# A change to a kernel

A Trainium2 kernel in Tile. Each change is traced through the code before it is run; then its result is given, and at the end why.

## The inputs

From the reference program:

~~~python
kernel_name = 'mk_adaln_attn_ffn_d1_seqx_r4_95f5b3'
~~~

The reference program's inputs, by name, type and shape:

~~~text
x: float32 [64, 64, 256]
condB_deltat: float32 [64]
itok_B_0_2: int32 [64]
L0_cond_amplitudes: float32 [64]
L0_cond_frequencies: float32 [64]
L0_attn_W_qkv: float32 [768, 256]
L0_attn_W_o: float32 [256, 256]
L0_attn_log_gamma: float32 [16]
L0_cond2_W1: float32 [256, 64]
L0_cond2_b1: float32 [64]
L0_cond2_v: float32 [64]
L0_ffn_clip_x: float32 [1]
L0_ffn_clip_down: float32 [1]
L0_ffn_w_gate: float32 [704, 256]
L0_ffn_w_up: float32 [704, 256]
L0_ffn_w_down: float32 [256, 704]
~~~

## The kernel

This version passes the check below. Parts that the changes do not touch are left out, as marked.

~~~python
import math
from contextlib import ExitStack
import concourse.bass as bass
import concourse.tile as tile
from concourse import mybir, bass_isa
from concourse.masks import make_identity
from concourse._compat import with_exitstack
F32 = mybir.dt.float32
BF16 = mybir.dt.bfloat16
I32 = mybir.dt.int32
I8 = mybir.dt.int8
I16 = mybir.dt.int16
AF = mybir.ActivationFunctionType
ALU = mybir.AluOpType
AX = mybir.AxisListType
P = 128
NEG = -1e30
QMAX = 127.0
LN_EPS = 1e-5
MAGIC = 12582912.0
@with_exitstack
def adaln_attn_ffn(
# ... lines 23 to 25 left out
    delta: bass.AP,
    itok: bass.AP,
    amp: bass.AP,
    freq: bass.AP,
    w_qkv: bass.AP,
    w_o: bass.AP,
    log_gamma: bass.AP,
    w1: bass.AP,
    b1: bass.AP,
# ... lines 35 to 41 left out
):
    nc = tc.nc
    B, S, D = x.shape
    NH = log_gamma.shape[0]
    E = D // NH
    A = w1.shape[1]
    FF = w_gate.shape[0]
    assert (S, D, E, A) == (64, 256, 16, 64)
    NT = B * S
    NN = NT // P
    GT = 4
    GW = GT * P
    GB = GW // S
    NG = NN // GT
    NPR = NH // 2
    NC = (FF + P - 1) // P
    LAST = FF - (NC - 1) * P
    xt = x.rearrange("b s d -> (b s) d").rearrange("(g t p) d -> g p t d", t=GT, p=P)
    ot = out.rearrange("b s d -> (b s) d").rearrange("(g t p) d -> g p t d", t=GT, p=P)
    const = ctx.enter_context(tc.tile_pool(name="const", bufs=1))
    big = ctx.enter_context(tc.tile_pool(name="big", bufs=1))
    xg = [
        const.tile([P, GT, D], F32, tag=f"x{g}", name=f"x{g}") for g in range(NG)
    ]
    def c32(name, *free):
        return const.tile([P, *free], F32, name=name)
    ident, identb = c32("ident", P), const.tile([P, P], BF16, name="identb")
    w1s, b1s, vb = c32("w1s", 2, A), c32("b1s", 1), c32("vb", P)
    clips, csig = c32("clips", 2), c32("csig", 2)
    hm = c32("hm", 2)
    pre, post, cloze = c32("pre", S), c32("post", S), c32("cloze", S)
    cs, sel, cnt = c32("cs", 2, NN), c32("sel", 3, NN), c32("cnt", NN)
    gam = c32("gam", 4, 2, 2 * S)
    wqT, wkT, wvT, woT = (c32(n, 2, D) for n in ("wqT", "wkT", "wvT", "woT"))
    wgT = const.tile([P, 2, FF], BF16, name="wgT")
    wuT = const.tile([P, 2, FF], BF16, name="wuT")
    wdT = const.tile([P, NC + 1, D], BF16, name="wdT")
    wscale = const.tile([P, 2, NC], F32, name="wscale")
    wdq = const.tile([P, 2, (NC + 1) * P], BF16, name="wdq")
    sd = const.tile([P, 2], F32, name="sd")
    dsc = const.tile([P, D], F32, name="dsc")
    def act_scale(cols, k, scale, inv, pt):
        mx = const.tile([P, 1], F32, name=f"mx{k}")
        nc.vector.tensor_reduce(mx, cols, AX.X, ALU.max)
        allmx = const.tile([P, 1], F32, name=f"allmx{k}")
        nc.tensor.transpose(pt, mx.to_broadcast([P, P]), ident)
        nc.vector.tensor_reduce(allmx, pt, AX.X, ALU.max)
        nc.vector.tensor_scalar(
            scale, allmx, csig[:, k : k + 1], 1.0 / QMAX, ALU.mult, ALU.mult
        )
        nc.vector.reciprocal(inv, scale)
    def busy(dst, n):
        for _ in range(n):
            nc.tensor.matmul(
                dst, wgT[:, 0, 0:P], wgT[:, 0, 0 : dst.shape[-1]], start=True, stop=True
            )
    with ExitStack() as actx:
        pool = actx.enter_context(tc.tile_pool(name="att", bufs=2))
        ps = actx.enter_context(
            tc.tile_pool(name="att_ps", bufs=4, space=bass.MemoryType.PSUM)
        )
        ps_sc = actx.enter_context(
            tc.tile_pool(name="att_sc", bufs=4, space=bass.MemoryType.PSUM)
# ... lines 105 to 115 left out
        pool_a = big.tile([P, 5, 2, GW], F32, tag="last", name="pooled_a")
        pool_b = big.tile([P, NG - 5, 2, GW], F32, name="pooled_b")
        pooled = [pool_a[:, g] if g < 5 else pool_b[:, g - 5] for g in range(NG)]
        xam = big.tile([P, 2 * NG + 2], F32, name="xam")
        spare = [False]
        def bank(name):
            if spare[0]:
                t = ps_sc.tile([P, 2, 2, 2 * S], F32, tag="sc", name=name)
                return t.rearrange("p i f c -> p (i f c)")
            return ps.tile([P, 512], F32, tag="bank", name=name)
        T = {}
        def scale_ys(g):
            if g == 0:
                ys = pool.tile([P, GT, D], F32, tag="ys", name="ys_0", bufs=1)
                for t in range(GT):
                    nc.scalar.activation(
                        ys[:, t], xg[0][:, t], AF.Copy, scale=cs[:, 1, t : t + 1]
                    )
                T["ys", g] = ys
                return
            tn = slice(g * GT, (g + 1) * GT)
            ys = pool.tile([P, GT, D], F32, tag="ys", name=f"ys_{g}", bufs=1)
            nc.gpsimd.tensor_tensor(
                ys, xg[g], cs[:, 1, tn].unsqueeze(2).to_broadcast([P, GT, D]), ALU.mult
            )
            T["ys", g] = ys
        def rotate(g, ts=range(GT)):
            xs, ys = xg[g], T["ys", g]
            if ts[0] == 0:
                xr = pool.tile([P, GT, D], F32, tag="xr", name=f"xr_{g}", bufs=1)
                T["xr", g] = xr
            else:
                xr = T["xr", g]
            if ts[-1] == GT - 1:
                del T["ys", g]
            for t in ts:
                c = cs[:, 0, g * GT + t : g * GT + t + 1]
                nc.vector.scalar_tensor_tensor(
                    xr[:, t, 0:P], xs[:, t, 0:P], c, ys[:, t, P:D], ALU.mult, ALU.subtract
                )
                nc.vector.scalar_tensor_tensor(
                    xr[:, t, P:D], xs[:, t, P:D], c, ys[:, t, 0:P], ALU.mult, ALU.add
                )
        def transposed_pair(g, u):
            dst = pool.tile([P, 2, GW], F32, tag="xT", name=f"x2T_{g}_{u}")
            pt = bank(f"px2T_{g}_{u}")
            for kc in range(2):
                for k in range(2):
                    nc.tensor.transpose(
                        pt[:, (2 * kc + k) * P : (2 * kc + k + 1) * P],
                        xg[g][:, 2 * u + k, kc * P : (kc + 1) * P],
# ... lines 167 to 173 left out
        def transposed(src, g, name):
            dst = pool.tile([P, 2, GW], F32, tag="xT", name=f"{name}_{g}")
            for kc in range(2):
                pt = bank(f"p{name}_{g}_{kc}")
                for t in range(GT):
                    nc.tensor.transpose(
                        pt[:, t * P : (t + 1) * P], src[:, t, kc * P : (kc + 1) * P], ident
                    )
                nc.scalar.copy(dst[:, kc, :], pt)
            return dst
        def by_token(g, r, w, name, between=None):
            xT = T["xT", g]
            pk = bank(f"{name}_{g}_{r}")
            for i in range(2):
                t = 2 * r + i
                for kc in range(2):
                    nc.tensor.matmul(
                        pk[:, i * D : (i + 1) * D],
                        xT[:, kc, t * P : (t + 1) * P],
                        w[:, kc, :],
                        start=(kc == 0),
                        stop=(kc == 1),
                    )
                if i == 0 and between:
                    between()
            return pk
        def keys(g, first=None, between=None):
            ssq = pool.tile([P, GT * NH], F32, tag="ssq", name=f"ssq_{g}")
            pks = []
            for r in range(2):
                pk = first if r == 0 and first else by_token(g, r, wkT, "pk")
                sq = pool.tile([P, 512], F32, tag="sq", name=f"sq_{g}_{r}")
                nc.scalar.activation(sq, pk, AF.Square)
                nc.vector.tensor_reduce(
                    ssq[:, r * 2 * NH : (r + 1) * 2 * NH],
                    sq.rearrange("p (h e) -> p h e", e=E),
                    AX.X,
                    ALU.add,
                )
                pks.append(pk)
                if r == 0 and between:
                    between()
            T["pk", g] = pks, ssq
        lneps = const.tile([P, 1], F32, name="lneps")
        def key_root(g):
            root = pool.tile([P, GT * NH], F32, tag="root", name=f"root_{g}")
            nc.scalar.activation(root, T["pk", g][1], AF.Sqrt, scale=1.0 / E, bias=lneps)
            T["root", g] = root
        def key_norm(g):
            pks, ssq = T.pop(("pk", g))
            var = pool.tile([P, GT * NH], F32, tag="var", name=f"var_{g}")
            nc.vector.tensor_scalar(var, ssq, 1.0 / E, LN_EPS, ALU.mult, ALU.add)
            root = T.pop(("root", g))
            r0 = pool.tile([P, GT * NH], F32, tag="r0", name=f"r0_{g}")
            nc.vector.reciprocal(r0, root)
            r1 = pool.tile([P, GT * NH], F32, tag="r1", name=f"r1_{g}")
            nc.vector.tensor_mul(r1, r0, r0)
            nc.vector.tensor_mul(r1, r1, var)
            nc.vector.tensor_scalar(r1, r1, -0.5, 1.5, ALU.mult, ALU.add)
            nc.vector.tensor_mul(r1, r1, r0)
            kn = pool.tile([P, GT, D], F32, tag="kn", name=f"kn_{g}", bufs=1)
            for r in range(2):
                nc.vector.tensor_tensor(
                    kn[:, 2 * r : 2 * r + 2, :].rearrange("p t (h e) -> p (t h) e", e=E),
                    pks[r].rearrange("p (h e) -> p h e", e=E),
                    r1[:, r * 2 * NH : (r + 1) * 2 * NH]
                    .unsqueeze(2)
                    .to_broadcast([P, 2 * NH, E]),
                    ALU.mult,
                )
            T["kn", g] = kn
        def keys_transposed(g):
            kn = T.pop(("kn", g))
            kT = pool.tile([P, 2, GW], F32, tag="kT", name=f"kT_{g}")
            for hf in range(2):
                pt = bank(f"pkT_{g}_{hf}")
                for t in range(GT):
                    nc.tensor.transpose(
                        pt[:, t * P : (t + 1) * P], kn[:, t, hf * P : (hf + 1) * P], ident
                    )
                nc.scalar.copy(kT[:, hf, :], pt)
            T["kT", g] = kT
        def queries(g):
            xT = T["xT", g]
            qbd = pool.tile([P, 2, GB, 2, S], F32, tag="qbd", name=f"qbd_{g}")
            for hf in range(2):
                pq = bank(f"pq_{g}_{hf}")
                for kc in range(2):
                    nc.tensor.matmul(
                        pq,
                        wqT[:, kc, hf * P : (hf + 1) * P],
# ... lines 265 to 268 left out
                for k in range(2):
                    nc.scalar.activation(
                        qbd[:, hf, :, k, :],
                        pq.rearrange("p (b s) -> p b s", s=S),
                        AF.Copy,
                        scale=hm[:, k : k + 1],
                    )
            T["qbd", g] = qbd
        def values(g):
            v = pool.tile([P, GT, D], F32, tag="v", name=f"v_{g}")
            for r in range(2):
                pv = by_token(g, r, wvT, "pv")
                nc.scalar.copy(
                    v[:, 2 * r : 2 * r + 2, :].rearrange("p t d -> p (t d)"), pv
                )
            T["v", g] = v
            del T["xT", g]
        def scores(g, r):
            qbd, kT = T["qbd", g], T["kT", g]
            banks = [
                ps_sc.tile([P, 2, 2, 2 * S], F32, tag="sc", name=f"psc_{g}_{r}_{p}")
                for p in range(4)
            ]
            for i in range(2):
                for hf in range(2):
                    for p in range(4):
                        rows = slice(32 * p, 32 * p + 32)
                        for k in range(2):
                            b = 4 * r + 2 * i + k
                            nc.tensor.matmul(
                                banks[p][k * S : (k + 1) * S, i, hf, :],
                                kT[rows, hf, b * S : (b + 1) * S],
                                qbd[rows, hf, b].rearrange("p k t -> p (k t)"),
                                start=True,
                                stop=True,
                            )
            T["psc", g, r] = banks
        def decay(g, r, on_pool=()):
            banks = T.pop(("psc", g, r))
            at = pool.tile([P, 4, 2, 2, 2, S], F32, tag="at", name=f"at_{g}_{r}")
            for p in range(4):
                dst = at[:, p].rearrange("p i f k t -> p i (f k t)")
                scores = banks[p].rearrange("p i f c -> p i (f c)")
                by = (
                    gam[:, p]
                    .rearrange("p f c -> p (f c)")
                    .unsqueeze(1)
                    .to_broadcast([P, 2, 4 * S])
                )
                if p in on_pool:
                    nc.scalar.copy(dst, scores)
                    nc.gpsimd.tensor_tensor(dst, dst, by, ALU.mult)
                else:
                    nc.vector.tensor_tensor(dst, scores, by, ALU.mult)
            T["at", g, r] = at
        def weighted(g, r):
# ... lines 325 to 329 left out
            for i in range(2):
                for hf in range(2):
                    for p in range(4):
                        for k in range(2):
                            half = slice(k * S, (k + 1) * S)
                            pair = hf * 4 + p
                            nc.tensor.matmul(
                                pys[k][32 * p : 32 * p + 32, i, hf, :],
                                v[half, 2 * r + i, pair * 2 * E : (pair + 1) * 2 * E],
# ... lines 339 to 343 left out
        def diagonal(g, r):
            pys = T.pop(("py", g, r))
            yT = pool.tile([P, 2, 2, 2, S], F32, tag="yT", name=f"yT_{g}_{r}")
            for k in range(2):
                y = yT.rearrange("p i f k t -> p (i f) k t")[:, :, k, :]
                q = pys[k].rearrange("p i f c -> p (i f) c")
                nc.scalar.activation(y, q[:, :, 0:S], AF.Copy, scale=hm[:, 0:1])
                nc.vector.scalar_tensor_tensor(
                    y, q[:, :, S : 2 * S], hm[:, 1:2], y, ALU.mult, ALU.add
                )
            T["yT", g, r] = yT
        def output(g, r):
            yT = T.pop(("yT", g, r))
            po = bank(f"po_{g}_{r}")
            for i in range(2):
                for hf in range(2):
                    nc.tensor.matmul(
                        po[:, i * D : (i + 1) * D],
                        yT[:, i, hf].rearrange("p k t -> p (k t)"),
# ... lines 363 to 367 left out
        def residual(g, r):
            xr = xg[g][:, 2 * r : 2 * r + 2, :].rearrange("p t d -> p (t d)")
            nc.vector.tensor_tensor(xr, T.pop(("po", g, r)), xr, ALU.add)
            if r and g < NG // 2:
                nc.sync.dma_start(out=ot[g], in_=xg[g])
        def mask_bias(g):
            tn = slice(g * GT, (g + 1) * GT)
            bias = pool.tile([P, GT, S], F32, tag="bias", name=f"bias_{g}")
            tmp = pool.tile([P, GT, S], F32, tag="biast", name=f"biast_{g}", bufs=1)
            for i, m in enumerate((pre, post, cloze)):
                dst = bias if i == 0 else tmp
                nc.gpsimd.tensor_tensor(
                    dst,
                    m.unsqueeze(1).to_broadcast([P, GT, S]),
                    sel[:, i, tn].unsqueeze(2).to_broadcast([P, GT, S]),
                    ALU.mult,
                )
                if i:
                    nc.gpsimd.tensor_tensor(bias, bias, tmp, ALU.add)
            T["bias", g] = bias
        both = (0, 1)
        def span(us):
            return slice(us[0], us[-1] + 1), slice(2 * us[0], 2 * us[-1] + 2)
        def hidden(g, us=both):
            pu, _ = span(us)
            pa = bank(f"pa_{g}_{us[0]}")[:, 0 : len(us) * P]
            x2v = T.pop(("x2T", g, us)).rearrange("p c (u k l) -> p c k u l", k=2, l=P)
            for kc in range(2):
                for k in range(2):
                    nc.tensor.matmul(
                        pa[k * A : (k + 1) * A, :],
                        w1s[:, kc, :],
# ... lines 400 to 403 left out
            th = pool.tile([P, 2 * P], F32, tag="th", name=f"th_{g}_{us[0]}")
# ... lines 405 to 407 left out
        def token_scores(g, us=both):
            psr = bank(f"psr_{g}_{us[0]}")[:, 0 : len(us) * P]
            nc.tensor.matmul(psr, vb, T.pop(("th", g, us)), start=True, stop=True)
            T["psr", g, us] = psr
        def token_scores_by_pair(g):
            psr = bank(f"psr_{g}")[:, 0 : 2 * P]
            for u in both:
                nc.tensor.matmul(
                    psr[:, u * P : (u + 1) * P],
                    vb,
                    T.pop(("th", g, (u,))),
                    start=True,
                    stop=True,
                )
            T["psr", g, both] = psr
        def softmax_shift(g, us=both, by=nc.vector):
# ... lines 424 to 426 left out
            if ms is None:
                ms = pool.tile([P, GT, S], F32, tag="ms", name=f"ms_{g}")
                T["ms", g] = ms
            ms = ms[:, pt]
            nc.vector.tensor_tensor(
                ms,
                T.pop(("psr", g, us)).rearrange("p (t l) -> p t l", l=S),
                T["bias", g][:, pt],
                ALU.add,
            )
            mx = pool.tile([P, GT], F32, tag="mx", name=f"mx_{g}_{us[0]}")[:, 0:n]
            nc.vector.tensor_reduce(mx, ms, AX.X, ALU.max)
            by.tensor_tensor(
                ms, ms, mx.unsqueeze(2).to_broadcast([P, n, S]), ALU.subtract
            )
        def softmax_power(g, us=both):
            ms = T["ms", g][:, span(us)[1]]
            nc.scalar.activation(ms, ms, AF.Exp)
        def softmax_exp(g, us=both):
            softmax_shift(g, us)
            softmax_power(g, us)
        def softmax_div(g, us=both, by=nc.vector):
# ... lines 449 to 451 left out
            ssum = pool.tile([P, GT], F32, tag="ssum", name=f"ssum_{g}_{us[0]}")[:, 0:n]
            nc.vector.tensor_reduce(ssum, ms, AX.X, ALU.add)
            rs = pool.tile([P, GT], F32, tag="rs", name=f"rs_{g}_{us[0]}")[:, 0:n]
            c = g * GT + 2 * us[0]
            nc.vector.tensor_mul(rs, ssum, cnt[:, c : c + n])
            nc.vector.reciprocal(rs, rs)
            by.tensor_tensor(
                ms, ms, rs.unsqueeze(2).to_broadcast([P, n, S]), ALU.mult
            )
        def weights_transposed(g, us=both, by_act=False):
# ... lines 462 to 464 left out
            for i, u in enumerate(us):
                nc.tensor.transpose(pp[:, i * P : (i + 1) * P], msv[:, u, :], ident)
            pT = pool.tile([P, GT, S], F32, tag="pT", name=f"pT_{g}_{us[0]}")
            pTv = pT[:, pt].rearrange("p t j -> p (t j)")
# ... lines 469 to 473 left out
        def pooling(g, us=both, kcs=(0, 1)):
# ... lines 475 to 482 left out
            for kc in kcs:
                for t in range(2 * us[0], 2 * us[-1] + 2):
                    for dh in range(2):
                        cols = slice(kc * P + dh * 64, kc * P + (dh + 1) * 64)
                        for k in range(2):
                            half = slice(k * S, (k + 1) * S)
                            nc.tensor.matmul(
                                pls[k][dh * 64 : (dh + 1) * 64, kc, t, :],
                                xs[half, t, cols],
# ... lines 492 to 495 left out
        def pooling_half(g, kc):
# ... lines 497 to 503 left out
            for t in range(GT):
                for dh in range(2):
                    cols = slice(kc * P + dh * 64, kc * P + (dh + 1) * 64)
                    for k in range(2):
                        half = slice(k * S, (k + 1) * S)
                        nc.tensor.matmul(
                            pls[k][dh * 64 : (dh + 1) * 64, t, :],
                            xs[half, t, cols],
# ... lines 512 to 516 left out
        def maxima_half(g, kc):
            for k in range(2):
                col = 2 * g + k if kc == 0 else 2 * NG + k
                nc.vector.tensor_reduce(
                    xam[:, col : col + 1],
                    T["plh", g, kc][k],
                    AX.XY,
                    ALU.max,
                    apply_absolute_value=True,
                )
        def copies_half(g, kc):
            pv = pooled[g].rearrange("p c (t k j) -> p c t k j", k=2, j=S)
            for k in range(2):
                nc.scalar.copy(pv[:, kc, :, k, :], T["plh", g, kc][k])
        def pooled_copies(g, us=both, ks=(0, 1)):
            pls, pt = T["pl", g, us], span(us)[1]
            pv = pooled[g].rearrange("p c (t k j) -> p c t k j", k=2, j=S)
            for k in ks:
                nc.scalar.copy(pv[:, :, pt, k, :], pls[k][:, :, pt])
        def pooled_maxima(g, us=both, from_copies=False):
            pls, pt = T["pl", g, us], span(us)[1]
            pv = pooled[g].rearrange("p c (t k j) -> p c t k j", k=2, j=S)
            for k in range(2):
                col = 2 * g + k if us[0] == 0 else 2 * NG + k
                nc.vector.tensor_reduce(
                    xam[:, col : col + 1],
                    pv[:, :, pt, k, :] if from_copies else pls[k][:, :, pt],
                    AX.XYZ,
                    ALU.max,
                    apply_absolute_value=True,
                )
        def pooling_out(g, us=both):
            pooled_copies(g, us)
            pooled_maxima(g, us, from_copies=True)
            del T["pl", g, us]
        with tc.tile_pool(name="prep", bufs=1) as prep:
            V = nc.vector
            def p32(name, *free):
                return prep.tile([P, *free], F32, name=name)
            lgb = p32("lgb", NH)
            row3 = prep.tile([1, 3, S], F32, name="row3")
            assert B == S
            tib = prep.tile([P, B], I32, name="tib")
            wq_nat, wo_nat = p32("wq_nat", 6, D), p32("wo_nat", 2, D)
            v1s = p32("v1s", 1)
            wqv = w_qkv.rearrange("(c p) d -> p c d", p=P)
            nc.scalar.dma_start(out=row3[:, 0], in_=delta.unsqueeze(0))
            nc.sync.dma_start(out=row3[:, 1], in_=freq.unsqueeze(0))
            nc.scalar.dma_start(out=row3[:, 2], in_=amp.unsqueeze(0))
            nc.sync.dma_start(out=xg[0][:, 0:2], in_=xt[0][:, 0:2])
            for c in (0, 2, 4):
                nc.sync.dma_start(out=wq_nat[:, c : c + 2, :], in_=wqv[:, c : c + 2, :])
                if c == 2:
                    nc.sync.dma_start(out=xg[0][:, 2:4], in_=xt[0][:, 2:4])
            nc.sync.dma_start(out=wo_nat, in_=w_o.rearrange("(c p) d -> p c d", p=P))
            nc.sync.dma_start(out=tib, in_=itok.partition_broadcast(P))
            nc.sync.dma_start(out=xg[1], in_=xt[1])
            nc.sync.dma_start(out=w1s, in_=w1.rearrange("(c p) a -> p c a", p=P))
            for k in range(2):
                rows = slice(k * A, (k + 1) * A)
                nc.sync.dma_start(out=b1s[rows], in_=b1.rearrange("(a o) -> a o", o=1))
                nc.sync.dma_start(out=v1s[rows], in_=v1.rearrange("(a o) -> a o", o=1))
            nc.sync.dma_start(out=clips[:, 0:1], in_=clip_x.partition_broadcast(P))
            nc.sync.dma_start(out=clips[:, 1:2], in_=clip_down.partition_broadcast(P))
            for g in range(2, NG):
                nc.sync.dma_start(out=xg[g], in_=xt[g])
            ones, col, sq32 = p32("ones", P), p32("col", P), p32("sq32", 32)
            row, tok = p32("row", 1), p32("tok", 1)
            V.memset(ones, 1.0)
            idle = bank("idle_0")
            def idle_0(n):
                for _ in range(n):
                    nc.tensor.matmul(idle[:, 0:P], ones, ones, start=True, stop=True)
            idle_0(3)
            rows_f, rows_a = bank("rows_f"), bank("rows_a")
            for i, rows in ((1, rows_f), (2, rows_a)):
                for k in range(2):
                    half = rows[k * S : (k + 1) * S]
                    dl = row3[:, 0].rearrange("o (n k) -> o k n", k=2)[:, k]
                    for dst, col_of, row_of in (
                        (half[:, 1 : 1 + NN], ones[0:1, 0:S], dl),
                        (half[:, 0:1], row3[:, i], ones[0:1, 0:1]),
                    ):
                        nc.tensor.matmul(dst, col_of, row_of, start=True, stop=True)
            idle_0(2)
            V.tensor_tensor_scan(col, ones, ones, -1.0, ALU.mult, ALU.add)
            V.transpose(sq32, col[:, 0:32])
            for k in range(P // 32):
                rows = slice(32 * k, 32 * (k + 1))
                V.tensor_scalar_add(row[rows], sq32[rows, 0:1], 32.0 * k)
            V.tensor_scalar(ident, col, row, None, ALU.is_equal)
            V.memset(lneps, LN_EPS)
            halfpi = p32("halfpi", 1)
            V.memset(halfpi, math.pi / 2.0)
            center, cb, rb = p32("center", P), p32("cb", P), p32("rb", 1)
            def block(dst, src):
                V.tensor_scalar(
                    dst, src, -(E - 1) / 2.0, 1.0 / E, ALU.add, ALU.mult
                )
                V.tensor_scalar(dst, dst, MAGIC, MAGIC, ALU.add, ALU.subtract)
            block(cb, col)
            nc.scalar.preload_act_table_set("natural_log_exp_and_others")
            nc.scalar.dma_start(out=lgb, in_=log_gamma.partition_broadcast(P))
            ang, turns, aabs = (p32(n, NN) for n in ("ang", "turns", "aabs"))
            lna, adt, sc = p32("lna", 1), p32("adt", NN), p32("sc", 2, NN)
            nc.scalar.activation(lna, rows_a[:, 0:1], AF.Ln)
            nc.scalar.activation(adt, rows_a[:, 1 : 1 + NN], AF.Exp, scale=lna)
            V.tensor_scalar_mul(ang, rows_f[:, 1 : 1 + NN], rows_f[:, 0:1])
            V.tensor_scalar(turns, ang, 1.0 / (2.0 * math.pi), MAGIC, ALU.mult, ALU.add)
            V.tensor_scalar_sub(turns, turns, MAGIC)
            c1 = 6.28125
            c2 = math.floor((2.0 * math.pi - c1) * 2.0**21) / 2.0**21
            c3 = 2.0 * math.pi - c1 - c2
            for part in (c1, c2, c3):
                V.scalar_tensor_tensor(ang, turns, -part, ang, ALU.mult, ALU.add)
            lim = 3.1415925
            V.tensor_scalar(ang, ang, lim, -lim, ALU.min, ALU.max)
            V.scalar_tensor_tensor(aabs, ang, -1.0, ang, ALU.mult, ALU.max)
            nc.scalar.activation(sc[:, 1, :], ang, AF.Sin)
            nc.scalar.activation(sc[:, 0, :], aabs, AF.Sin, bias=halfpi, scale=-1.0)
            block(rb, row)
            V.tensor_scalar(cb, cb, rb, 1.0 / E, ALU.is_equal, ALU.mult)
            V.tensor_sub(center, ident, cb)
            for k in (1, 0):
                V.tensor_mul(cs[:, k, :], sc[:, k, :], adt)
            def turn(dst, src, by, c):
                pt = bank(f"pw_{dst.name}")
                for kc in range(2):
                    for i in range(2):
                        nc.tensor.matmul(
                            pt[:, kc * D + i * P : kc * D + (i + 1) * P],
                            src[:, c + i, kc * P : (kc + 1) * P],
                            by,
                            start=True,
                            stop=True,
                        )
                return dst.rearrange("p c d -> p (c d)"), pt
            def turned(*args):
                spare[0] = True
                w, pt = turn(*args)
                spare[0] = False
                return w, pt
            def first_transposed(u):
                pt = bank(f"pxT_0_{u}")
                for kc in range(2):
                    for k in range(2):
                        nc.tensor.transpose(
                            pt[:, (2 * kc + k) * P : (2 * kc + k + 1) * P],
                            xr0[:, 2 * u + k, kc * P : (kc + 1) * P],
                            ident,
                        )
                nc.scalar.copy(
                    T["xT", 0][:, :, u * 2 * P : (u + 1) * 2 * P],
                    pt.rearrange("p (c l) -> p c l", c=2),
                )
            scale_ys(0)
            w, pt = turned(wqT, wq_nat, ident, 0)
            wk, ptk = turned(wkT, wq_nat, center, 2)
            rotate(0, range(2))
            gneg, gexp, gln, lgam = (
                p32(n, NH) for n in ("gneg", "gexp", "gln", "lgam")
            )
            V.scalar_tensor_tensor(gneg, lgb, -1.0, lgb, ALU.mult, ALU.min)
            for k in range(2):
                rows = slice(k * S, (k + 1) * S)
                V.tensor_scalar_add(tok[rows], row[rows], -float(k * S))
            V.tensor_copy(wk, ptk)
            rotate(0, range(2, GT))
            xr0 = T.pop(("xr", 0))
            T["xT", 0] = pool.tile([P, 2, GW], F32, tag="xT", name="xT_0")
            first_transposed(0)
            idle_0(1)
            nc.scalar.preload_act_table_set("natural_log_exp_and_others")
            nc.scalar.activation(gexp, gneg, AF.Exp)
            nc.scalar.activation(gln, gexp, AF.Ln, bias=1.0)
            pk0 = by_token(0, 0, wkT, "pk", lambda: first_transposed(1))
            V.tensor_copy(w, pt)
            V.tensor_scalar(hm[:, 0:1], sq32[:, 0:1], float(E), None, ALU.is_lt)
            V.tensor_scalar(hm[:, 1:2], hm[:, 0:1], -1.0, 1.0, ALU.mult, ALU.add)
            lag, npre = p32("lag", S), p32("npre", 2)
            V.tensor_scalar(lag, col[:, 0:S], tok, 0.0, ALU.subtract, ALU.max)
            V.scalar_tensor_tensor(lgam, lgb, 0.0, gln, ALU.min, ALU.subtract)
            for hf in range(2):
                V.tensor_tensor(
                    gam[:, :, hf, :].rearrange("p a (k t) -> p a k t", k=2),
                    lag.unsqueeze(1).unsqueeze(1).to_broadcast([P, 4, 2, S]),
                    lgam[:, hf * NPR : (hf + 1) * NPR]
                    .rearrange("p (a k) -> p a k", k=2)
                    .unsqueeze(3)
                    .to_broadcast([P, 4, 2, S]),
                    ALU.mult,
                )
            scale_ys(1)
            def powers_masks():
                nc.scalar.activation(gam, gam, AF.Exp)
                for k in range(2):
                    gk = gam[k * S : (k + 1) * S].rearrange("p a b (k t) -> p (a b k) t", k=2)
                    nc.gpsimd.affine_select(
                        out=gk, in_=gk, compare_op=ALU.is_ge, fill=0.0, base=0,
                        pattern=[[0, NH], [1, S]], channel_multiplier=-1,
                    )
                for m, op in ((pre, ALU.is_gt), (post, ALU.is_lt), (cloze, ALU.is_equal)):
                    V.tensor_scalar(m, col[:, 0:S], tok, NEG, op, ALU.mult)
                V.tensor_scalar_add(npre[:, 0:1], tok, 1.0)
                V.tensor_scalar(npre[:, 1:2], tok, -1.0, float(S), ALU.mult, ALU.add)
                V.tensor_copy(identb, ident)
                V.memset(vb, 0.0)
            keys(0, pk0, powers_masks)
            tf = p32("tf", NN)
            for k in range(2):
                rows = slice(k * S, (k + 1) * S)
                V.tensor_copy(
                    tf[rows].rearrange("p (u k) -> p u k", k=2),
                    tib[rows].rearrange("p (u c k) -> p u c k", c=2, k=2)[:, :, k, :],
                )
            V.tensor_single_scalar(sel[:, 0, :], tf, 0.0, ALU.is_equal)
            V.tensor_single_scalar(sel[:, 1, :], tf, 1.0, ALU.is_equal)
            V.tensor_add(sel[:, 2, :], sel[:, 0, :], sel[:, 1, :])
            w, pt = turned(wvT, wq_nat, ident, 4)
            nc.scalar.copy(w, pt)
            key_root(0)
            queries(0)
            w, pt = turned(woT, wo_nat, ident, 0)
            key_norm(0)
            for k in range(2):
                half = slice(k * A, (k + 1) * A)
                V.tensor_scalar_mul(vb[half, half], ones[half, half], v1s[half])
            V.tensor_copy(w, pt)
            V.tensor_scalar(sel[:, 2, :], sel[:, 2, :], -1.0, 1.0, ALU.mult, ALU.add)
            V.tensor_scalar_mul(cnt, sel[:, 2, :], float(S - 1))
            for k in range(2):
                V.scalar_tensor_tensor(
                    cnt, sel[:, k, :], npre[:, k : k + 1], cnt, ALU.mult, ALU.add
                )
            rotate(1)
            scale_ys(2)
            values(0)
            keys_transposed(0)
        wprep = actx.enter_context(tc.tile_pool(name="wprep", bufs=1))
        full = (NC - 1) * P
        wnat, wint = [], []
        for j, w in enumerate((w_gate, w_up)):
            nat = wprep.tile([P, NC, D], F32, name=f"wnat_{j}")
            nc.sync.dma_start(
                out=nat[:, 0 : NC - 1, :],
                in_=w[0:full, :].rearrange("(c p) d -> p c d", p=P),
            )
            for k in range(2):
                nc.sync.dma_start(
                    out=nat[k * LAST : (k + 1) * LAST, NC - 1, :], in_=w[full:, :]
                )
            wnat.append(nat)
        nat = wprep.tile([P, 2, FF], F32, name="wnat_d")
        nc.sync.dma_start(out=nat, in_=w_down.rearrange("(c p) i -> p c i", p=P))
        wnat.append(nat)
        wscales = [wscale[:, 0, :], wscale[:, 1, :], sd]
        winv = wprep.tile([P, 3, NC], F32, name="winv")
        w8 = [
            wprep.tile(list(nat.shape), I8, tag="w8", name=f"w8_{j}")
            for j, nat in enumerate(wnat)
        ]
        def weight_scale(j):
            n = NC if j < 2 else 2
            sc = wscales[j]
            nc.vector.tensor_reduce(
                sc, wnat[j], AX.X, ALU.max, apply_absolute_value=True
            )
            nc.vector.tensor_scalar_mul(sc, sc, 1.0 / QMAX)
            nc.vector.reciprocal(winv[:, j, :n], sc)
        def weight_round(j):
            for i in range(NC if j < 2 else 2):
                nc.scalar.activation(
                    w8[j][:, i, :], wnat[j][:, i, :], AF.Copy, scale=winv[:, j, i : i + 1]
                )
        def weight_widen(j):
            if j < 2:
                q = wprep.tile([P, NC, D], BF16, tag="wq", name=f"wq_{j}")
                nc.vector.tensor_copy(q, w8[j])
            else:
                q = wdq
                nc.vector.tensor_copy(q[:, :, 0:FF], w8[j])
                nc.vector.memset(q[:, :, FF : FF + P], 0.0)
                nc.vector.tensor_copy(q[:, :, FF + P :], q[:, :, full:FF])
            wint.append(q)
        def weight_transpose(j):
            q = wint[j]
            for c in range(NC):
                n = P if c < NC - 1 else LAST
                nc.sync.dma_start_transpose(
                    out=(wgT, wuT)[j][:, :, c * P : c * P + n], in_=q[:n, c, :]
                )
        for step in range(1, NG):
# ... lines 809 to 816 left out
            if p + 1 < NG:
                rotate(p + 1)
                if p + 2 < NG:
                    scale_ys(p + 2)
# ... lines 821 to 905 left out
        warm = const.tile([P, 1], F32, name="warm")
        nc.scalar.activation(warm, hm[:, 0:1], AF.Silu)
        pooled_maxima(q)
        pooling_half(a, 0)
# ... lines 910 to 922 left out
        sx = const.tile([P, 1], F32, name="sx")
        rx = const.tile([P, 1], F32, name="rx")
        act_scale(xam, 0, sx, rx, pmx0)
        busy(idle, 6)
    with ExitStack() as fctx:
        fp = fctx.enter_context(tc.tile_pool(name="ffn", bufs=1))
        assert 2 * LAST == P
        NP = NG // 2
        NF = 2 * (NC - 1)
        ps_f = ctx.enter_context(ExitStack())
        fw = ps_f.enter_context(tc.tile_pool(name="ffnw", bufs=2))
        ps_g = ps_f.enter_context(
            tc.tile_pool(name="ps_g", bufs=2, space=bass.MemoryType.PSUM)
        )
        xq = fp.tile([P, 2, NT], BF16, name="xq")
        hT = [
            (fp if j < NP - 1 else big).tile(
# ... lines 940 to 943 left out
        ham = fp.tile([P, NP * NC + 1], F32, name="ham")
# ... lines 945 to 955 left out
        wsx = fp.tile([P, 2, NC], F32, name="wsx")
        def to_int16(dst, src, inv, by_dve=False):
            if by_dve:
                nc.vector.tensor_scalar_mul(dst.bitcast(I16), src, inv)
            else:
                nc.scalar.activation(dst.bitcast(I16), src, AF.Copy, scale=inv)
        def clipped(dst):
            nc.vector.tensor_scalar(
                dst, dst.bitcast(I16), QMAX, -QMAX - 1.0, ALU.min, ALU.max
            )
        def integers(dst, src, inv, by_dve=False):
            to_int16(dst, src, inv, by_dve)
            clipped(dst)
        def first_tokens(g, kc):
            return xq[:, kc, g * GW : (g + 1) * GW], pooled[g][:, kc]
# ... lines 971 to 976 left out
        CHUNKS = (
# ... lines 978 to 985 left out
        STEPS = """
# ... lines 987 to 996 left out
        def step(what, i):
            if what == "t":
                x8s[i] = fw.tile([P, 2, GW], I8, tag="x8", name=f"x8_{i}")
# ... lines 1000 to 1005 left out
            wide = c < NC - 1
            ns = slice(ks[0], ks[-1] + 1) if wide else slice(0, 1)
            if what in "gu":
                w = wgT if what == "g" else wuT
                dst = ps_g.tile([P, 2, GW], F32, tag=f"p{what}", name=f"p{what}_{i}")
                for kc in range(2):
                    for k in ks:
                        g = 2 * j + k
                        nc.tensor.matmul(
                            dst[:, k, :] if wide else dst[k * LAST : (k + 1) * LAST, 0, :],
                            w[:, kc, c * P : min((c + 1) * P, FF)],
                            xq[:, kc, g * GW : (g + 1) * GW],
                            start=(kc == 0),
# ... lines 1019 to 1021 left out
            elif what == "s":
                gates[i] = fw.tile([P, 2, GW], F32, tag="gate", name=f"gate_{i}", bufs=3)
# ... lines 1024 to 1027 left out
            elif what == "c":
                ups[i] = fw.tile([P, 2, GW], F32, tag="up", name=f"up_{i}")
# ... lines 1030 to 1032 left out
            elif what == "p":
                hs[i] = hT[j][:, 2 * c + ns.start : 2 * c + ns.stop, :]
                if on_pool:
                    nc.gpsimd.tensor_tensor(hs[i], gates.pop(i), ups.pop(i), ALU.mult)
                else:
                    nc.vector.scalar_tensor_tensor(
                        hs[i], pgu.pop(("u", i)), wsx[:, 1, c : c + 1], gates.pop(i),
                        ALU.mult, ALU.mult,
                    )
            else:
                nc.vector.tensor_reduce(
                    ham[:, i : i + 1], hs.pop(i), AX.XY, ALU.max, apply_absolute_value=True
                )
        for s in STEPS.split():
            step(s[0], int(s[1:]))
        assert not (pgu or gates or ups or x8s or hs)
        for hc in range(2):
            pw = ps_g.tile([P, 2, 2 * GW], BF16, tag="pg", name=f"pwd_{hc}")
            for c in range(NC + 1):
                nc.tensor.transpose(
                    pw[:, 0, c * P : (c + 1) * P], wdq[:, hc, c * P : (c + 1) * P], identb
                )
# ... lines 1055 to 1058 left out
        pd = ps_g.tile([P, 2, GW], F32, tag="pu", name="pd")
        for hc in range(2):
            nc.tensor.transpose(
                pd[:, 0, hc * P : (hc + 1) * P],
                sd[:, hc : hc + 1].to_broadcast([P, P]),
# ... lines 1064 to 1066 left out
        idle = ps_g.tile([P, 2, GW], F32, tag="pg", name="idle")
        busy(idle[:, 0, :], 4)
        ps_f.close()
        fw = fctx.enter_context(tc.tile_pool(name="ffnd", bufs=2))
        ps_d = fctx.enter_context(
            tc.tile_pool(name="ps_d", bufs=4, space=bass.MemoryType.PSUM)
        )
        sh = fp.tile([P, 1], F32, name="sh")
        rh = fp.tile([P, 1], F32, name="rh")
        pmx = ps_d.tile([P, P], F32, tag="pmx", name="pmx_1", bufs=1)
        act_scale(ham[:, 0:nham], 1, sh, rh, pmx)
        busy(ps_d.tile([P, GW], F32, tag="idle", name="idle_f", bufs=1), 8)
        hq = {}
        def quantize(g):
            j, k = divmod(g, 2)
            if k == 0:
                hq[j] = fw.tile([P, NF + 1, GW], BF16, tag="hq", name=f"hq_{j}")
            rows = slice(k, NF + 1 - k, 2)
            at = 0
            for n in (1, 1, 2) if g == 0 else (2, 2) if g == NG - 1 else (4,):
                cols = slice(at * P, (at + n) * P)
                at += n
                dst, h = hq[j][:, rows, cols], hT[j][:, rows, cols]
                if g == NG - 1:
                    h8 = fw.tile([P, NC - 1, 2 * P], I8, tag="h8", name=f"h8_{at}", bufs=1)
# ... lines 1092 to 1100 left out
        def down(g):
# ... lines 1102 to 1105 left out
            for r in range(2):
                tiles = slice(2 * r, 2 * r + 2)
                for n in (1, 1) if g == NG - 1 and r else (2,):
                    pdn = ps_d.tile([P, n, D], F32, tag="pdn", name=f"pdn_{g}_{at}")
                    for i in range(n):
                        tok = slice((at + i) * P, (at + i + 1) * P)
                        for c in range(NC):
                            last = c == NC - 1
                            nc.tensor.matmul(
                                pdn[:, i, :],
                                hq[j][:, NF if last else 2 * c + k, tok],
                                wdT[:, c + k if last else c, :],
                                start=(c == 0),
                                stop=(c == NC - 1),
                            )
                    some = slice(at, at + n)
                    at += n
                    y, by = (
                        (res[:, some], nc.gpsimd) if g < NG - 1 else (pdn, nc.vector)
                    )
                    nc.vector.tensor_tensor(
                        y, pdn, dsc.unsqueeze(1).to_broadcast([P, n, D]), ALU.mult
                    )
                    if plain:
                        xr = xg[g][:, some, :]
                        by.tensor_tensor(xr, y, xr, ALU.add)
                        nc.sync.dma_start(out=ot[g][:, some, :], in_=xr)
            if not plain:
                nc.gpsimd.dma_start(out=ot[g], in_=res, accum_op=ALU.add)
        for g in range(NG + 1):
            if g < NG:
# ... lines 1137 to 1142 left out
_INS = [
# ... lines 1144 to 1160 left out
def kernel(**inputs):
# ... lines 1162 to 1166 left out
    for name in _INS:
        a = _np.ascontiguousarray(inputs[name])
        arrays[f"in_{name}_dram"] = a
        args.append(
            nc.dram_tensor(
# ... lines 1172 to 1175 left out
    args.append(nc.dram_tensor("out_0_dram", shape, F32, kind="ExternalOutput").ap())
# ... lines 1177 to 1181 left out
~~~

## The check

Each version is built for the chip and then run in the instruction-level simulator with its race detector on. The run must end, and the outputs must be finite and agree with the reference within bounds. A version can fail by a data race, a semaphore race, a deadlock, NaN or inf, wrong values, a read of memory that it has not written, or a refusal by the build. The simulator fills memory that was never written with NaN and refuses most reads of bytes that still belong to an earlier tile. Tile gives a tile its slot at its first write; tiles of one tag take their slots in the order in which the code first writes them, while other ready work may be reordered; a deadlock over slots is found when the kernel is built.

## Change 1, to the kernel above

~~~diff
--- before.py
+++ after.py
@@ -553,23 +553,25 @@
             V = nc.vector
             def p32(name, *free):
                 return prep.tile([P, *free], F32, name=name)
-            lgb = p32("lgb", NH)
+            lmin, lgr = p32("lmin", NH), prep.tile([1, NH], F32, name="lgr")
             row3 = prep.tile([1, 3, S], F32, name="row3")
             assert B == S
-            tib = prep.tile([P, B], I32, name="tib")
+            tir = prep.tile([1, B], I32, name="tir")
+            tfr = prep.tile([1, B], F32, name="tfr")
             wq_nat, wo_nat = p32("wq_nat", 6, D), p32("wo_nat", 2, D)
             v1s = p32("v1s", 1)
             wqv = w_qkv.rearrange("(c p) d -> p c d", p=P)
             nc.scalar.dma_start(out=row3[:, 0], in_=delta.unsqueeze(0))
             nc.sync.dma_start(out=row3[:, 1], in_=freq.unsqueeze(0))
             nc.scalar.dma_start(out=row3[:, 2], in_=amp.unsqueeze(0))
+            nc.scalar.dma_start(out=lgr, in_=log_gamma.unsqueeze(0))
             nc.sync.dma_start(out=xg[0][:, 0:2], in_=xt[0][:, 0:2])
             for c in (0, 2, 4):
                 nc.sync.dma_start(out=wq_nat[:, c : c + 2, :], in_=wqv[:, c : c + 2, :])
                 if c == 2:
                     nc.sync.dma_start(out=xg[0][:, 2:4], in_=xt[0][:, 2:4])
+                    nc.sync.dma_start(out=tir, in_=itok.unsqueeze(0))
             nc.sync.dma_start(out=wo_nat, in_=w_o.rearrange("(c p) d -> p c d", p=P))
-            nc.sync.dma_start(out=tib, in_=itok.partition_broadcast(P))
             nc.sync.dma_start(out=xg[1], in_=xt[1])
             nc.sync.dma_start(out=w1s, in_=w1.rearrange("(c p) a -> p c a", p=P))
             for k in range(2):
@@ -599,6 +601,8 @@
                     ):
                         nc.tensor.matmul(dst, col_of, row_of, start=True, stop=True)
             idle_0(2)
+            rows_g = rows_f[:, S : S + NH]
+            nc.tensor.matmul(rows_g, ones[0:1, :], lgr, start=True, stop=True)
             V.tensor_tensor_scan(col, ones, ones, -1.0, ALU.mult, ALU.add)
             V.transpose(sq32, col[:, 0:32])
             for k in range(P // 32):
@@ -616,7 +620,6 @@
                 V.tensor_scalar(dst, dst, MAGIC, MAGIC, ALU.add, ALU.subtract)
             block(cb, col)
             nc.scalar.preload_act_table_set("natural_log_exp_and_others")
-            nc.scalar.dma_start(out=lgb, in_=log_gamma.partition_broadcast(P))
             ang, turns, aabs = (p32(n, NN) for n in ("ang", "turns", "aabs"))
             lna, adt, sc = p32("lna", 1), p32("adt", NN), p32("sc", 2, NN)
             nc.scalar.activation(lna, rows_a[:, 0:1], AF.Ln)
@@ -676,26 +679,35 @@
             gneg, gexp, gln, lgam = (
                 p32(n, NH) for n in ("gneg", "gexp", "gln", "lgam")
             )
-            V.scalar_tensor_tensor(gneg, lgb, -1.0, lgb, ALU.mult, ALU.min)
+            V.tensor_copy(tfr, tir)
+            V.tensor_scalar(lmin, rows_g, 0.0, None, ALU.min)
+            V.scalar_tensor_tensor(gneg, lmin, 2.0, rows_g, ALU.mult, ALU.subtract)
+            V.tensor_copy(wk, ptk)
+            rotate(0, range(2, GT))
             for k in range(2):
                 rows = slice(k * S, (k + 1) * S)
                 V.tensor_scalar_add(tok[rows], row[rows], -float(k * S))
-            V.tensor_copy(wk, ptk)
-            rotate(0, range(2, GT))
+            lag, npre = p32("lag", S), p32("npre", 2)
+            V.tensor_scalar(lag, col[:, 0:S], tok, 0.0, ALU.subtract, ALU.max)
             xr0 = T.pop(("xr", 0))
             T["xT", 0] = pool.tile([P, 2, GW], F32, tag="xT", name="xT_0")
             first_transposed(0)
+            rows_t = rows_a[:, S : S + B]
+            nc.tensor.matmul(rows_t, ones[0:1, :], tfr, start=True, stop=True)
             idle_0(1)
             nc.scalar.preload_act_table_set("natural_log_exp_and_others")
             nc.scalar.activation(gexp, gneg, AF.Exp)
             nc.scalar.activation(gln, gexp, AF.Ln, bias=1.0)
             pk0 = by_token(0, 0, wkT, "pk", lambda: first_transposed(1))
             V.tensor_copy(w, pt)
-            V.tensor_scalar(hm[:, 0:1], sq32[:, 0:1], float(E), None, ALU.is_lt)
-            V.tensor_scalar(hm[:, 1:2], hm[:, 0:1], -1.0, 1.0, ALU.mult, ALU.add)
-            lag, npre = p32("lag", S), p32("npre", 2)
-            V.tensor_scalar(lag, col[:, 0:S], tok, 0.0, ALU.subtract, ALU.max)
-            V.scalar_tensor_tensor(lgam, lgb, 0.0, gln, ALU.min, ALU.subtract)
+            tf = p32("tf", NN)
+            for k in range(2):
+                rows = slice(k * S, (k + 1) * S)
+                V.tensor_copy(
+                    tf[rows].rearrange("p (u k) -> p u k", k=2),
+                    rows_t[rows].rearrange("p (u c k) -> p u c k", c=2, k=2)[:, :, k, :],
+                )
+            V.tensor_sub(lgam, lmin, gln)
             for hf in range(2):
                 V.tensor_tensor(
                     gam[:, :, hf, :].rearrange("p a (k t) -> p a k t", k=2),
@@ -707,6 +719,8 @@
                     ALU.mult,
                 )
             scale_ys(1)
+            V.tensor_scalar(hm[:, 0:1], sq32[:, 0:1], float(E), None, ALU.is_lt)
+            V.tensor_scalar(hm[:, 1:2], hm[:, 0:1], -1.0, 1.0, ALU.mult, ALU.add)
             def powers_masks():
                 nc.scalar.activation(gam, gam, AF.Exp)
                 for k in range(2):
@@ -722,13 +736,6 @@
                 V.tensor_copy(identb, ident)
                 V.memset(vb, 0.0)
             keys(0, pk0, powers_masks)
-            tf = p32("tf", NN)
-            for k in range(2):
-                rows = slice(k * S, (k + 1) * S)
-                V.tensor_copy(
-                    tf[rows].rearrange("p (u k) -> p u k", k=2),
-                    tib[rows].rearrange("p (u c k) -> p u c k", c=2, k=2)[:, :, k, :],
-                )
             V.tensor_single_scalar(sel[:, 0, :], tf, 0.0, ALU.is_equal)
             V.tensor_single_scalar(sel[:, 1, :], tf, 1.0, ALU.is_equal)
             V.tensor_add(sel[:, 2, :], sel[:, 0, :], sel[:, 1, :])
~~~

### Trace

1. Hunks in order.
 - Tiles: `lgb` becomes `lmin` [P,16] and `lgr` [1,16]. `tib` becomes `tir` [1,64] I32 and `tfr` [1,64] F32.
 - DMAs: `lgr` is loaded on the scalar queue after `amp`. `tir` is loaded on the sync queue inside the `c == 2` trip. The two partition-broadcast loads are gone.
 - PE: a matmul into `rows_g = rows_f[:, S : S + NH]`, and later one into `rows_t = rows_a[:, S : S + B]`.
 - DVE: `tfr`, `lmin` and a new `gneg` formula. `tok` and `lag` move, `tf` moves up and reads PSUM, `lgam` becomes `tensor_sub`, and the two `hm` writes move below `scale_ys(1)`.

2. Sizes. D=256 and E=16 give NH=16. S=64 and `assert B == S` give B=64, NT=4096, NN=32. `rows_f` and `rows_a` are [P,512] F32 tiles, one 2 KiB bank each. The first matmuls write columns 0 (`half[:, 0:1]`) and 1..32 (`1 : 1 + NN`). `rows_g` covers columns 64..79 and `rows_t` 64..127, so neither overlaps columns 0..32 and both fit in 512.

3. Does `start=True` of the new matmuls harm columns 0..32? The Trainium skill says in its PSUM page that the first matmul of a group clears the written-bits of the whole bank and the quadrants written, but not the data. Every matmul into these banks is `start=True, stop=True`, with one K=1 pass, so no later matmul accumulates on those bits. Columns 0..32 keep their values for `lna`, `adt` and `ang`.

4. Operands of the new matmuls. `ones[0:1, :]` is [1,128] stationary from partition 0, and `lgr` is [1,16] moving from partition 0: K=1, M=128, N=16. The output is [128,16] in PSUM. The second has N=64. Both operands are F32, as in the earlier `col_of`/`row_of` matmuls. `ones` is filled by `V.memset(ones, 1.0)` before. `tfr` is F32 because `V.tensor_copy(tfr, tir)` converts, so no I32 reaches PE. That copy stands before the `rows_t` matmul in the code, so Tile records the dependency.

5. DMA shapes. `log_gamma.unsqueeze(0)`: `NH = log_gamma.shape[0]`, and the old broadcast filled [P,NH], so it is one-dimensional and the result is [1,16], matching `lgr`. `itok` previously filled [P,B] by `partition_broadcast(P)`, so `itok.unsqueeze(0)` is [1,64], I32 to I32 as before. Neither DMA casts, which matters since they go through hardware descriptor generation.

6. The formulas. Old: `gneg = min(-lg, lg) = -|lg|`. New: 2·min(lg,0) − lg. For lg=−0.3: −0.6+0.3=−0.3. For lg=0.3: 0−0.3=−0.3. Equal. Old `lgam = min(lg,0) - gln`; new `lmin - gln`. Equal. Operand rule: `scalar_tensor_tensor(gneg, lmin, 2.0, rows_g, ...)` has one SBUF tensor and one PSUM tensor, within the limit of one PSUM tensor input for a VectorE instruction. `lmin` reads one PSUM tensor and writes SBUF.

7. The `tf` copy. For k=0, partitions 0..63 read `rows_t[0:64]` as (u c k) with u=16, selecting c=0, so columns 4u and 4u+1. For k=1, partitions 64..127 select columns 4u+2 and 4u+3. The destination is (u k) = 16·2 = 32 = NN. Indices are the same as with `tib`, and each partition of `rows_t` holds all 64 tokens because the stationary vector is all ones. Small integer tokens stay exact in fp32.

8. Moved reads.
 - `lag` reads `col` and `tok`. `tok[rows]` is now written in the loop directly above, for both halves, and `row` comes from the earlier loop.
 - `npre` is allocated before `powers_masks` writes it.
 - `tf` is written before the `sel` comparisons.
 - `hm` is written before `keys(0, ...)`. Its first printed reader is in `queries(0)`, later. `scale_ys(1)` reads `xg[1]` and `cs` only, and `by_token` and `first_transposed` do not touch `hm`.
 - `w` and `pt` at `V.tensor_copy(w, pt)` are still the `turned(wqT, ...)` pair, since the new lines rebind only `rows` and `k`, and `first_transposed` has its own local `pt`.

9. Do longer lives of `rows_f` and `rows_a` close a cycle over the 4 slots of tag "bank"? First writes: `idle_0` (1), `rows_f` (2), `rows_a` (3), `pxT_0_0` (4), `pk_0_0` (5), `pxT_0_1` (6), then `pk_0_1` (7). The `turned` banks go to the "sc" tag.
 - Tile 5 can take the slot of `idle_0`, whose last write `idle_0(1)` stands before it, or the slot of `pxT_0_0` once the scalar copy is done.
 - Tile 6 can take that of `rows_f`, whose last reader is `gneg`, or that of `pxT_0_0`. `gneg` needs `lmin` and the `rows_g` matmul, and that matmul needs the `lgr` load.
 - Tile 7 can take that of `rows_a`, whose last reader is the `tf` copy. That copy precedes `keys(0, ...)` in the code.
 The `tf` copy needs `tir`, `tfr` and the `rows_t` matmul, and none of these needs tile 5, 6 or 7. Even in strict rotation each slot's release hangs only on earlier work, so no cycle.

10. Could the engine queues close one? On DVE, `V.tensor_copy(w, pt)` before `tf` waits on the wqT matmuls, which precede. On PE, `rows_t` waits on `tfr`, on DVE just before `lmin`, which waits on a sync DMA that has no wait on compute. The `rows_g` matmul waits on a scalar-queue DMA issued ahead of every printed activation in this block. No back edge appears.

11. PSUM bank conflicts. ACT reads `rows_a` (`lna`, `adt`) while PE might write `rows_t`; DVE reads `rows_f` (`ang`) while PE might write `rows_g`; DVE reads `rows_t`. Columns are disjoint but banks are shared, and the hardware collides by bank and quadrant. Tile tracks same-bank accesses of two engines within one tensor and serializes them, and all these go through slices of the same tile. The two halves' reads on DVE are one engine in order.

12. Written before read: `rows_g` and `rows_t` are written on all 128 partitions over exactly the columns read. `lgr`, `tir` and `tfr` are [1,n] and fully written. The removed `lgb` and `tib` have no remaining name in the prep block, which is printed whole. Their removed loads take away only their own waits.

13. Space. "prep" loses 64+256 bytes of data and gains 64+64+256+256, a growth of 320 bytes per partition. The pool closes before "wprep", whose `wnat` tiles are larger. The growth is small; the total cannot be formed from the printed lines.

14. Left out: parts of `queries`, `key_norm`, `scores` and later stages. None of them is changed, and they receive the same `hm`, `gam`, `sel` and `cnt` values.

15. Weighing. No fault emerged. The riskiest new access is the late `rows_t` write and its `tf` read in the reused `rows_a` bank. It is closed by `tf` standing before `keys(0, pk0, powers_masks)` and by columns 64..127 being fully written. The forecast is a pass.

Verdict before the run: it passes the check (chance of passing: 90 in 100).

### Result

The version passed the check.

## Why change 1 passed

A near version read memory that it had not written, or went out of bounds:

~~~text
RuntimeError: Attempt to read data for sbuf tensor lgr_114 (id: 45) accessed memory that's uninitialized
~~~

From that version to this one:

~~~diff
--- before.py
+++ after.py
@@ -565,4 +565,5 @@
             nc.sync.dma_start(out=row3[:, 1], in_=freq.unsqueeze(0))
             nc.scalar.dma_start(out=row3[:, 2], in_=amp.unsqueeze(0))
+            nc.scalar.dma_start(out=lgr, in_=log_gamma.unsqueeze(0))
             nc.sync.dma_start(out=xg[0][:, 0:2], in_=xt[0][:, 0:2])
             for c in (0, 2, 4):
@@ -570,4 +571,5 @@
                 if c == 2:
                     nc.sync.dma_start(out=xg[0][:, 2:4], in_=xt[0][:, 2:4])
+                    nc.sync.dma_start(out=tir, in_=itok.unsqueeze(0))
             nc.sync.dma_start(out=wo_nat, in_=w_o.rearrange("(c p) d -> p c d", p=P))
             nc.sync.dma_start(out=xg[1], in_=xt[1])
@@ -619,6 +621,4 @@
             block(cb, col)
             nc.scalar.preload_act_table_set("natural_log_exp_and_others")
-            nc.scalar.dma_start(out=lgr, in_=log_gamma.unsqueeze(0))
-            nc.scalar.dma_start(out=tir, in_=itok.unsqueeze(0))
             ang, turns, aabs = (p32(n, NN) for n in ("ang", "turns", "aabs"))
             lna, adt, sc = p32("lna", 1), p32("adt", NN), p32("sc", 2, NN)
~~~

The easiest place to break is the new read of `lgr` by `nc.tensor.matmul(rows_g, ones[0:1, :], lgr, start=True, stop=True)`. It stands right after `idle_0(2)`, well ahead of the place where the old kernel loaded `lgb`. Tile derives its dependencies from accesses in code order, so a read written above its load cannot wait for that load.

The passing version writes `nc.scalar.dma_start(out=lgr, in_=log_gamma.unsqueeze(0))` right after the `amp` load. The write of `lgr` therefore precedes the matmul in the code, and the matmul waits for it.

The near version had that load after `nc.scalar.preload_act_table_set("natural_log_exp_and_others")`, which is the old place of the `lgb` load and comes after the matmul. The message names `lgr_114` as read while uninitialized, which fits that order. The rule comes from the code order, from Tile's dependency tracking and from the message.

In the near version `tir` was also loaded there, yet still above its reader `V.tensor_copy(tfr, tir)`. Its move is not what the message reports.

The rest holds: `rows_g` takes columns 64 to 79, clear of columns 0 to 32. Every matmul into that bank has `start=True, stop=True`, and the Trainium skill's PSUM page says that such a clear touches written-bits, not data.

On a chip. No chip run of this version is shown, and a pass in the simulator leaves that open.

The trace in hindsight. The forecast was right. Step 10 came nearest to the decisive point: "The `rows_g` matmul waits on a scalar-queue DMA issued ahead of every printed activation in this block". It used the load's place to exclude a cycle, not to show that `lgr` is written before the matmul reads it. Step 4 checked that order for `ones` and `tfr` but not for `lgr`, and step 12 says only "fully written". Step 15 named `rows_t` as the riskiest access instead.

Step 14 is false in a detail: it lists `key_norm` and `scores` among the functions with left-out parts, but both are printed whole; of the three it names, only `queries` has lines left out. The pass, the build included, settles the doubts of steps 9 and 10 over slots and queue cycles. Step 14 set aside left-out lines; the verdict did not rest on them.

To carry over. When a load that fed a late reader is to feed a matmul placed earlier, check that the `dma_start` stands above that matmul in the code, since Tile orders a read only after writes traced before it.
